# Moving the third-stage rank matmuls, counting and placement of the routed-expert dispatch into the start of the expert loop on the tensor and vector engines

A Trainium2 kernel in raw Bass, reviewed for correctness before it was run.

## The reference

~~~python
import numpy as np
import jax
import jax.numpy as jnp
def _softmax(x, axis=-1):
    return jax.nn.softmax(x, axis=axis)
def _gelu(x):
    return jax.nn.gelu(x, approximate=True)
def _silu(x):
    return jax.nn.silu(x)
def _sigmoid(x):
    return jax.nn.sigmoid(x)
def _layernorm(x, axis=-1, eps=1e-05):
    m = jnp.mean(x, axis=axis, keepdims=True)
    v = jnp.var(x, axis=axis, keepdims=True)
    return (x - m) / jnp.sqrt(v + eps)
def _scatter_add(tgt, idx, src, axis=0):
    return tgt.at[idx].add(src)
def _segment_sum(src, seg, n):
    return jax.ops.segment_sum(src, seg, n)
kernel_name = 'mk_flamingo_gated_d1_seqx_r4_eba8a0'
def setup_inputs(seed: int=0):
    np.random.seed(seed)
    _w = jnp.asarray
    def _rec_inputs():
        import jax
        import jax.numpy as jnp
        _rk = jax.random.key(seed)
        x = -0.0005207 + 1.001 * jax.random.normal(jax.random.fold_in(_rk, 1), (2, 1024, 256), jnp.float32)
        _lenS = 1024 - jax.random.randint(jax.random.fold_in(_rk, 7), (2,), 0, max(1, 1024 // 4) + 1, jnp.int32)
        _lenS2 = 77 - jax.random.randint(jax.random.fold_in(_rk, 8), (2,), 0, max(1, 77 // 4) + 1, jnp.int32)
        _ctx_1024P = jax.random.normal(jax.random.fold_in(_rk, 11), (2, 16, 256), jnp.float32)
        _ctx_1024c = jax.random.dirichlet(jax.random.fold_in(_rk, 511), 0.3 * jnp.ones((16,), jnp.float32), (2, 77))
        _ctx_1024t = jnp.einsum('bsk,bkd->bsd', _ctx_1024c, _ctx_1024P)
        _ctx_1024t = _ctx_1024t * jax.lax.rsqrt(jnp.mean(jnp.square(_ctx_1024t)) + 1e-12) * 0.953939
        ctx_1024 = 4.13588e-05 + 0.999923 * (_ctx_1024t + 0.3 * jax.random.normal(jax.random.fold_in(_rk, 611), (2, 77, 256), jnp.float32))
        _g = jax.random.normal(jax.random.fold_in(_rk, 9001), (2, 1), jnp.float32)
        _g = jnp.sign(_g) * jnp.maximum(jnp.abs(_g), 1.0) + (_g == 0) * 1.0
        g_xattn = _g[0]
        g_ffn = _g[1]
        return (x, ctx_1024, g_xattn, g_ffn)
    x, ctx_1024, g_xattn, g_ffn = _rec_inputs()
    def _L0_xattn_setup():
        import jax, jax.numpy as jnp
        import numpy as np
        D_MODEL = 256
        N_HEADS = 16
        HEAD_DIM = D_MODEL // N_HEADS
        key = jax.random.key(seed)
        ks = jax.random.split(key, 10)
        B, Lq, Lkv = (4, 128, 512)
        s = 1.0 / np.sqrt(D_MODEL)
        return {'q': jax.random.normal(ks[0], (B, Lq, D_MODEL), jnp.float32), 'kv': jax.random.normal(ks[1], (B, Lkv, D_MODEL), jnp.float32), 'Wq': jax.random.normal(ks[2], (D_MODEL, D_MODEL), jnp.float32) * s, 'bq': jnp.zeros((D_MODEL,), jnp.float32), 'Wk': jax.random.normal(ks[3], (D_MODEL, D_MODEL), jnp.float32) * s, 'bk': jnp.zeros((D_MODEL,), jnp.float32), 'Wv': jax.random.normal(ks[4], (D_MODEL, D_MODEL), jnp.float32) * s, 'bv': jnp.zeros((D_MODEL,), jnp.float32), 'Wo': jax.random.normal(ks[5], (D_MODEL, D_MODEL), jnp.float32) * s, 'bo': jnp.zeros((D_MODEL,), jnp.float32)}
    _L0_xattn_all = _L0_xattn_setup()
    _L0_xattn_in = {k: v for k, v in _L0_xattn_all.items() if k in ('Wq', 'bq', 'Wk', 'bk', 'Wv', 'bv', 'Wo', 'bo')}
    del _L0_xattn_all
    def _L0_ffn_setup():
        import jax, jax.numpy as jnp
        import numpy as np
        D, H, E, K = (256, 256, 8, 2)
        def _moe(x, router_w, w_in, b_in, w_out, b_out):
            B, S, Dm = x.shape
            T = B * S
            x2 = x.reshape(T, Dm)
            logits = x2 @ router_w
            probs = jax.nn.softmax(logits, axis=-1)
            top_p, top_e = jax.lax.top_k(probs, K)
            flat_e = top_e.reshape(-1)
            flat_p = top_p.reshape(-1)
            tok = jnp.repeat(jnp.arange(T), K)
            order = jnp.argsort(flat_e)
            se, sp, st = (flat_e[order], flat_p[order], tok[order])
            xd = x2[st]
            N = xd.shape[0]
            h = jnp.zeros((N, H), x.dtype)
            for e in range(E):
                m = (se == e)[:, None]
                h = h + jnp.where(m, jax.nn.gelu(xd @ w_in[e] + b_in[e]), 0.0)
            y = jnp.zeros((N, Dm), x.dtype)
            for e in range(E):
                m = (se == e)[:, None]
                y = y + jnp.where(m, h @ w_out[e] + b_out[e], 0.0)
            y = y * sp[:, None]
            out = jnp.zeros((T, Dm), x.dtype).at[st].add(y)
            return out.reshape(B, S, Dm)
        key = jax.random.key(seed)
        ks = jax.random.split(key, 5)
        s = lambda k, shape, scale: jax.random.normal(k, shape, dtype=jnp.float32) * scale
        return {'input_batch': s(ks[0], (2, 128, D), 1.0), 'router_w': s(ks[1], (D, E), D ** (-0.5)), 'w_in': s(ks[2], (E, D, H), D ** (-0.5)), 'b_in': jnp.zeros((E, H), jnp.float32), 'w_out': s(ks[3], (E, H, D), H ** (-0.5)), 'b_out': jnp.zeros((E, D), jnp.float32)}
    _L0_ffn_all = _L0_ffn_setup()
    _L0_ffn_in = {k: v for k, v in _L0_ffn_all.items() if k in ('router_w', 'w_in', 'b_in', 'w_out', 'b_out')}
    del _L0_ffn_all
    return {'x': x, 'ctx_1024': ctx_1024, 'g_xattn': g_xattn, 'g_ffn': g_ffn, 'L0_xattn_Wq': _L0_xattn_in['Wq'], 'L0_xattn_bq': _L0_xattn_in['bq'], 'L0_xattn_Wk': _L0_xattn_in['Wk'], 'L0_xattn_bk': _L0_xattn_in['bk'], 'L0_xattn_Wv': _L0_xattn_in['Wv'], 'L0_xattn_bv': _L0_xattn_in['bv'], 'L0_xattn_Wo': _L0_xattn_in['Wo'], 'L0_xattn_bo': _L0_xattn_in['bo'], 'L0_ffn_router_w': _L0_ffn_in['router_w'], 'L0_ffn_w_in': _L0_ffn_in['w_in'], 'L0_ffn_b_in': _L0_ffn_in['b_in'], 'L0_ffn_w_out': _L0_ffn_in['w_out'], 'L0_ffn_b_out': _L0_ffn_in['b_out']}
def reference(x, ctx_1024, g_xattn, g_ffn, L0_xattn_Wq, L0_xattn_bq, L0_xattn_Wk, L0_xattn_bk, L0_xattn_Wv, L0_xattn_bv, L0_xattn_Wo, L0_xattn_bo, L0_ffn_router_w, L0_ffn_w_in, L0_ffn_b_in, L0_ffn_w_out, L0_ffn_b_out):
    import jax
    import jax.numpy as jnp
    def _L0_xattn_ref(q, kv, Wq, bq, Wk, bk, Wv, bv, Wo, bo):
        import jax, jax.numpy as jnp
        import numpy as np
        D_MODEL = 256
        N_HEADS = 16
        HEAD_DIM = D_MODEL // N_HEADS
        B, Lq, _ = q.shape
        Lkv = kv.shape[1]
        qh = (q @ Wq.T + bq).reshape(B, Lq, N_HEADS, HEAD_DIM)
        kh = (kv @ Wk.T + bk).reshape(B, Lkv, N_HEADS, HEAD_DIM)
        vh = (kv @ Wv.T + bv).reshape(B, Lkv, N_HEADS, HEAD_DIM)
        scale = 1.0 / np.sqrt(HEAD_DIM).astype(np.float32)
        scores = jnp.einsum('bqhd,bkhd->bhqk', qh, kh) * scale
        attn = jax.nn.softmax(scores, axis=-1)
        ctx = jnp.einsum('bhqk,bkhd->bqhd', attn, vh).reshape(B, Lq, D_MODEL)
        out = ctx @ Wo.T + bo
        return out
    def _L0_ffn_ref(input_batch, router_w, w_in, b_in, w_out, b_out):
        import jax, jax.numpy as jnp
        import numpy as np
        D, H, E, K = (256, 256, 8, 2)
        def _moe(x, router_w, w_in, b_in, w_out, b_out):
            B, S, Dm = x.shape
            T = B * S
            x2 = x.reshape(T, Dm)
            logits = x2 @ router_w
            probs = jax.nn.softmax(logits, axis=-1)
            top_p, top_e = jax.lax.top_k(probs, K)
            flat_e = top_e.reshape(-1)
            flat_p = top_p.reshape(-1)
            tok = jnp.repeat(jnp.arange(T), K)
            order = jnp.argsort(flat_e)
            se, sp, st = (flat_e[order], flat_p[order], tok[order])
            xd = x2[st]
            N = xd.shape[0]
            h = jnp.zeros((N, H), x.dtype)
            for e in range(E):
                m = (se == e)[:, None]
                h = h + jnp.where(m, jax.nn.gelu(xd @ w_in[e] + b_in[e]), 0.0)
            y = jnp.zeros((N, Dm), x.dtype)
            for e in range(E):
                m = (se == e)[:, None]
                y = y + jnp.where(m, h @ w_out[e] + b_out[e], 0.0)
            y = y * sp[:, None]
            out = jnp.zeros((T, Dm), x.dtype).at[st].add(y)
            return out.reshape(B, S, Dm)
        return _moe(input_batch, router_w, w_in, b_in, w_out, b_out)
    x = x + jnp.tanh(g_xattn[0]) * _L0_xattn_ref(_layernorm(x, axis=-1), ctx_1024, L0_xattn_Wq, L0_xattn_bq, L0_xattn_Wk, L0_xattn_bk, L0_xattn_Wv, L0_xattn_bv, L0_xattn_Wo, L0_xattn_bo)
    x = x + jnp.tanh(g_ffn[0]) * _L0_ffn_ref(_layernorm(x, axis=-1), L0_ffn_router_w, L0_ffn_w_in, L0_ffn_b_in, L0_ffn_w_out, L0_ffn_b_out)
    return x
_drawn_inputs = setup_inputs
def setup_inputs(seed=0):
    import zlib
    import numpy as np
    out = dict(_drawn_inputs(seed))
    spreads = {'L0_xattn_bq': (0.0, 0.268),
     'L0_xattn_bk': (0.0, 0.8),
     'L0_xattn_bv': (0.0, 0.1),
     'L0_xattn_bo': (0.0, 0.1),
     'L0_ffn_b_in': (0.0, 0.315),
     'L0_ffn_b_out': (0.0, 0.1)}
    factors = {}
    for name, (base, spread) in spreads.items():
        noise = np.random.default_rng([zlib.crc32(name.encode()), seed]).standard_normal(out[name].shape)
        drawn = base * np.exp(spread * noise) if base else spread * noise
        out[name] = jnp.asarray(drawn.astype(out[name].dtype))
    for name, factor in factors.items():
        out[name] = (out[name] * factor).astype(out[name].dtype)
    return out
~~~

## The kernel before

This version passed the check below.

Parts that the change does not touch are left out, as marked.

~~~python
from contextlib import ExitStack
import numpy as np
import concourse.bass as bass
from concourse import mybir
F32 = mybir.dt.float32
F32R = mybir.dt.float32r
F16 = mybir.dt.float16
I32 = mybir.dt.int32
U32 = mybir.dt.uint32
ALU = mybir.AluOpType
ACT = mybir.ActivationFunctionType
AX_X = mybir.AxisListType.X
P = 128
BATCH, SEQ, D = 2, 1024, 256
KV, NH, DH = 77, 16, 16
E, TOPK = 8, 2
TOK = BATCH * SEQ
TILES = TOK // P
BLK = 4
BLOCKS = TILES // BLK
BN = BLK * P
HH = NH // 2
LAST = 2 * BLOCKS - 1
HALF = HH * KV
CH = 5
XP = 3
REST = 2 * KV - P
PAD = 32 - REST
HT = TILES // BATCH
STAGES = [(0, 8), (8, 12), (12, 16)]
SIZE = [t1 - t0 for t0, t1 in STAGES]
GT = [12, 4]
PAIRS = TOK * TOPK
ALL = (PAIRS - E) // P + E
UPTO = [(SIZE[0] * P * TOPK - E) // P + E, ((SIZE[0] + SIZE[1]) * P * TOPK - E) // P + E, ALL]
Q = TOPK * HT
SEGS = 4 * E
PACK = 8
WORDS = -(-ALL // PACK)
LIST = WORDS * PACK
XRING = 12
W = D + 1
XL = 8
REP = 12
YU = 5
YZ = 3
YC_AT = UPTO[0] + 9
COMBINE_AT = UPTO[0] + 7
YRING = 16
EPS = 1e-5
RUNS = [(0, PACK), (PACK, ALL)]
AFTER = {"count": 0, "place": 0, "experts_1": 1, "gates": 16}
def constants():
    p = np.arange(P)
    parts = {
        "ident": np.eye(P),
        "tri": (p[:, None] < p[None, :]),
        "mask_k": (p[:, None] // DH == np.arange(HH)[None, :]),
        "parity": np.stack([p // DH % 2 == s for s in range(2)], 1),
        "mask_kr": ((p[:, None] // 32 == p[None, :] // 32) & (p[:, None] // DH % 2 == 1)
                    & (p[None, :] % 32 >= PAD)),
        "mask_vm": (p[:, None] < KV) == (np.arange(32)[None, :] < DH),
        "mask_vr": ((p[:, None] // 32 == p[None, :] // 32) & (p[None, :] % 32 >= DH)
                    & (p[:, None] % 32 >= PAD)),
        "iota_t": np.broadcast_to(np.arange(LIST), (P, LIST)),
        "iota_e8": np.broadcast_to(np.arange(E) - E, (P, E)),
        "not_first_8": np.broadcast_to(np.arange(E * 8) % 8 != 0, (P, E * 8)),
        "not_first_4": np.broadcast_to(np.arange(E * 4) % 4 != 0, (P, E * 4)),
        "ones_s": np.ones((P, SEGS)),
        "step": np.broadcast_to(np.where(np.arange(SEGS) % E < E - 1, 1, 1 - E) * (np.arange(SEGS) < SEGS - 1),
                                (P, SEGS)),
        "bits": np.broadcast_to(float(E) ** (np.arange(LIST) % PACK), (P, LIST)),
        "out_row": p[:, None] + P * np.arange(TOPK * TILES)[None, :],
        "ones_a": np.broadcast_to(((p == 0) | (p == 64))[:, None], (P, P)),
        "ones_b": np.broadcast_to(((p == 32) | (p == 96))[:, None], (P, P)),
        "sel": np.stack([np.concatenate(
            [p[:, None] % 32 == 2 * h + (p[None, :] >= KV),
             (p[:, None] == p[None, :] // 32 * 32 + 2 * h + 1) & (p[None, :] % 32 >= PAD)], 1)
            for h in range(2)], 1),
    }
    place, cols, at = {}, [], 0
    for name, a in parts.items():
        a = np.asarray(a, np.float32).reshape(P, -1)
        place[name] = (at, at + a.shape[1])
        at += a.shape[1]
        cols.append(a)
    return np.ascontiguousarray(np.concatenate(cols, 1)), place
def empty_slots():
    t = np.zeros((ALL * P, W), np.float32)
    t[:, D] = PAIRS + np.arange(ALL * P)
    return t
def build(nc, a, place):
    ctx = ExitStack()
    with ctx:
        early, late = ExitStack(), ExitStack()
        def sb(name, shape, dt, st=ctx):
            return st.enter_context(nc.sbuf_tensor(name, shape, dt))
        def sem(name):
            return ctx.enter_context(nc.semaphore(name))
        n_small = place["sel"][0]
        x_sb = sb("x_sb", [P, TILES, D], F32)
        cst = sb("cst", [P, n_small], F32)
        gates_in = sb("gates_in", [P, 2], F32)
        tg = sb("tg", [P, 2], F32)
        w_hi = [sb(f"w{n}_hi", [P, E * 2 * D], F32R) for n in ("in", "out")]
        w_lo = [sb(f"w{n}_lo", [P, E * 2 * D], F32R) for n in ("in", "out")]
        btab = sb("btab", [P, E * D], F32R)
        ones_a = sb("ones_a", [P, P], F32R)
        ones_b = sb("ones_b", [P, P], F32R)
        tri16 = sb("tri16", [P, 2, P], F16)
        lg = sb("lg", [P, TILES, E], F32)
        zT_hi = sb("zT_hi", [P, 2, BN], F32R)
        zT_lo = sb("zT_lo", [P, 2, BN], F32R)
        c_sb = sb("c_sb", [P, 2, BN], F32)
        cT_hi = sb("cT_hi", [P, 2, BN], F32R)
        cT_lo = sb("cT_lo", [P, 2, BN], F32R)
        wo_hi = sb("wo_hi", [P, 2, D], F32R)
        wo_lo = sb("wo_lo", [P, 2, D], F32R)
        obias = sb("obias", [P, D], F32R)
        stage = sb("stage", [P, 2, 2 * D], F32)
        bcol = sb("bcol", [P, 6], F32)
        mx = sb("mx", [P, BLK, P], F32)
        st6 = sb("st6", [P, 2, BLK, 6], F32)
        mv = sb("mv", [P, 2, BLK, 2], F32)
        rstd = sb("rstd", [P, 2, BLK], F32)
        veps = sb("veps", [P, 2, BLK], F32)
        nm = sb("nm", [P, 2, BLK], F32)
        nb = sb("nb", [P, 2, BLK], F32)
        half = sb("half", [P, BLK], F32)
        z2T = sb("z2T", [P, 2, BN], F32)
        rw = sb("rw", [P, 2, E], F32)
        z2a = sb("z2a", [P, HT * W], F32)
        ptop = sb("ptop", [P, TOPK, TILES], F32)
        dst_i = sb("dst_i", [P, ALL], U32)
        pos_u = sb("pos_u", [P, len(STAGES), Q], U32)
        ex_i = sb("ex_i", [1, WORDS], I32)
        wq_hi = sb("wq_hi", [P, 2, D], F32R, early)
        wq_lo = sb("wq_lo", [P, 2, D], F32R, early)
        z_sb = sb("z_sb", [P, BLK, D], F32, early)
        kb_hi = [sb("kb_hi0", [P, 2, HALF], F32R, early)]
        kc_hi = [sb("kc_hi0", [P, 2, 2 * P], F32R, early)]
        kc_lo = [sb("kc_lo0", [P, 2, 2 * P], F32R, early)]
        kb_hi.append(sb("kb_hi1", [P, 2, HALF], F32R, early))
        kc_hi.append(sb("kc_hi1", [P, 2, 2 * P], F32R, early))
        kc_lo.append(sb("kc_lo1", [P, 2, 2 * P], F32R, early))
        sel = sb("sel", [P, 2, 2 * P], F32R, early)
        qT_hi = sb("qT_hi", [P, 3, BN], F32R, early)
# ... lines 148 to 213 left out
        def pair(name, n=2):
            return ctx.enter_context(nc.psum_tensor(name, [P, n, 512], F32))
        pG = pair("pG")
        pM = pair("pM")
        pA = pair("pA", 4)
        pS, pV = pA[:, 0:2, :], pA[:, 2:4, :]
        pZ2 = [pG, pM, pM, pG]
        pL = [pG, pG, pM, pG]
        pR = [pM, pS, pG]
        slots = nc.dram_tensor("slots", [ALL * P, W], F32, kind="Internal").ap()
        y_rows = nc.dram_tensor("y_rows", [PAIRS + ALL * P, D], F32, kind="Internal").ap()
# ... lines 225 to 260 left out
        def c(name):
            lo, hi = place[name]
            return cst[:, lo:hi]
        ident = c("ident")
# ... lines 265 to 289 left out
        def score_banks(n):
            return [pA[:, 0, :], pA[:, 1, :]] + ([pM[:, 0, :], pM[:, 1, :]] if n == LAST else
                                                 [pA[:, 2, :], pA[:, 3, :]])
        def den_bank(n):
            return pA[:, 1 if n == LAST else 3, :]
        def value_bank(n):
            return pM[:, 0, :] if n == LAST else pA[:, 2, :]
        def unit(blk, half):
            return (2 * blk + half) % 3
        block = ctx.enter_context(nc.Block())
        @block.sync
        def _(sp):
# ... lines 302 to 313 left out
            sp.dma_start(brow[0:1, :], a["bo"]).then_inc(s_brow, 16)
            sp.dma_start(gates_in[:], a["gates"]).then_inc(s_brow, 16)
            sp.dma_start(rw[:], a["router"].rearrange("(k p) e -> p k e", p=P)).then_inc(s_rw, 16)
            for b in range(2, BLOCKS):
# ... lines 318 to 383 left out
        def _(pool):
# ... lines 385 to 397 left out
            def split_weights(u0, u1):
                for u in range(u0, u1):
                    e, which = u // 2, u % 2
                    sl = slice(e * 2 * D, (e + 1) * 2 * D)
                    pool.wait_ge(s_stage[u % 2], 16 * (u // 2 + 1))
                    link(nc.gpsimd.tensor_copy(w_hi[which][:, sl], stage[:, u % 2, :]))
                    nc.gpsimd.tensor_tensor(w_lo[which][:, sl], stage[:, u % 2, :],
                                            w_hi[which][:, sl].bitcast(F32),
                                            ALU.subtract).then_inc(stage_used, 1)
            nc.gpsimd.memset(z2a[:, 0:BLK * D], 0.0).then_inc(bst_zero, 1)
# ... lines 408 to 512 left out
        def _(act):
# ... lines 514 to 549 left out
            def exp(b, s):
# ... lines 551 to 555 left out
                n = 1 if t == 2 else 2
                banks = pM[:] if 2 * b + h == LAST and t == 1 else pA[:, 2 * t % 4:2 * t % 4 + n, :]
                nc.scalar.activation(prob[:, at:at + n * BN].rearrange("p (a n) -> p a n", n=BN), banks,
                                     ACT.Exp).then_inc(exp_done, 1)
# ... lines 560 to 722 left out
        def _(dve):
# ... lines 724 to 892 left out
            def gates_end(n):
# ... lines 894 to 898 left out
                link(nc.vector.tensor_tensor(ptop[:, 1, t0:t1], ptop[:, 0, t0:t1], gd[:, t0:t1, E], ALU.mult))
            def count(n):
                s = SIZE[n]
                ps = pR[n][:, 1, :]
# ... lines 903 to 919 left out
            def count_first():
                got = count(0)
                nc.vector.tensor_copy(total[:], got)
                nc.vector.tensor_copy(nt_i[:, 0:E], got)
# ... lines 924 to 934 left out
            def count_second():
                link(nc.vector.tensor_tensor(tot2[:], total[:], count(1), ALU.add))
                ceil_tiles(tot2[:], 2 * E)
                link(nc.vector.tensor_tensor(seg[:, 2 * E:3 * E], nt[:, 2 * E:3 * E], nt[:, E:2 * E], ALU.subtract))
                segments(3 * E)
            def room_left():
                new = seg[:, 2 * E:3 * E]
                nc.vector.tensor_tensor(lead2[:], starts[:, 2 * E:3 * E], nt[:, E:2 * E], ALU.subtract)
# ... lines 943 to 951 left out
                link(nc.vector.scalar_tensor_tensor(out=up[:, 1, :], in0=lead2[:], scalar=float(P), in1=tot2[:],
                                                    op0=ALU.mult, op1=ALU.add))
            def count_third():
                link(nc.vector.tensor_tensor(tot3[:], tot2[:], count(2), ALU.add))
                ceil_tiles(tot3[:], 0)
                link(nc.vector.tensor_tensor(seg[:, 3 * E:SEGS], nt[:, 0:E], nt[:, 2 * E:3 * E], ALU.subtract))
                segments(SEGS)
            def place_pairs(n):
                s = SIZE[n]
                b_ = by_e(base, n)
# ... lines 962 to 974 left out
                                                    in1=jump[:].unsqueeze(1).broadcast_to(over),
                                                    op0=ALU.mult, op1=ALU.mult))
                link(nc.vector.tensor_tensor(p_, p_, g_, ALU.add))
                for k, hot in enumerate((m1, m2)):
                    last = nc.vector.tensor_tensor(seli[:, k * s:(k + 1) * s, :], p_, hot[:, 0:s, :], ALU.mult)
                link(last)
                link(nc.vector.tensor_reduce(pos[:, 0:TOPK * s], seli[:, 0:TOPK * s, :], AX_X, ALU.add))
                nc.vector.tensor_copy(pos_u[:, n, 0:TOPK * s], pos[:, 0:TOPK * s]).then_inc(pos_ready, 1)
            def experts(n, parts=range(4)):
                j0, j1 = ((0, PACK), (PACK, LIST))[n]
                segs = (E, SEGS)[n]
                over = [1, j1 - j0, segs]
                l_, f_ = le[:, j0:j1, 0:segs], ex_f[:, j0:j1]
                words = (j1 - j0) // PACK
                if 0 in parts:
                    link(nc.vector.tensor_tensor(l_, c("iota_t")[0:1, j0:j1].unsqueeze(2).broadcast_to(over),
                                                 ends[0:1, 0:segs].unsqueeze(1).broadcast_to(over), ALU.is_ge))
                if 1 in parts and n == 1:
                    link(nc.vector.tensor_tensor(l_, l_, c("step")[0:1, :].unsqueeze(1).broadcast_to(over), ALU.mult))
                if 2 in parts:
                    link(nc.vector.tensor_reduce(f_, l_, AX_X, ALU.add))
                if 3 in parts:
                    link(nc.vector.scalar_tensor_tensor(out=f_, in0=f_, scalar=float(E - 1),
                                                        in1=c("bits")[0:1, j0:j1], op0=ALU.min, op1=ALU.mult))
                    link(nc.vector.tensor_reduce(word[:, 0:words], f_.rearrange("p (a b) -> p a b", b=PACK), AX_X,
                                                 ALU.add))
                    nc.vector.tensor_copy(ex_i[:, n:n + words], word[:, 0:words]).then_inc(ex_ready, 1)
            for b in range(3):
                if b == 0:
                    reduce_max(0, 1, 0)
                    reduce_max(0, 1, 1)
                    split_z(1)
                    reduce_max(0, 1, 2)
                    reduce_max(0, 1, 3)
                    refine(0, 0)
                    stats1(2)
                elif b == 1:
                    split_c(0, 0)
                    split_c(0, 1)
                    stats1(3)
                    split_z(2)
                    residual(0)
                    stats2(0)
                    refine(1, 0)
                else:
                    residual(1)
                    stats2(1)
                    split_z(3)
                    refine(2, 0)
                normalise_attention(b, 0)
                split_q(b + 1, 0)
                if b == 2:
                    split_q(b + 1, 1)
                reduce_max(b + 1, 0, 0)
                reduce_max(b + 1, 0, 1)
                if b < 2:
                    split_q(b + 1, 1)
                reduce_max(b + 1, 0, 2)
                reduce_max(b + 1, 0, 3)
                if b:
                    split_c(b, 0)
                refine(b, 1)
                reduce_max(b + 1, 1, 0)
                normalise_attention(b, 1)
                reduce_max(b + 1, 1, 1)
                if b:
                    split_c(b, 1)
                    take_logits(b - 1)
                reduce_max(b + 1, 1, 2)
                reduce_max(b + 1, 1, 3)
                if b == 0:
                    output_bias()
            choose(0, 0)
            choose(0, 1)
            count_first()
            place_pairs(0)
            residual(2)
            refine(3, 0)
            normalise_attention(3, 0)
            stats2_ln(2)
            refine(3, 1)
            normalise_attention(3, 1)
            refine_std(2)
            split_c(3, 0)
            split_c(3, 1)
            experts(0)
            residual(3)
            stats2_ln(3)
            take_logits(2)
            refine_std(3)
            choose(1, 0)
            choose(1, 1)
            gates_start(0)
            count_second()
            place_pairs(1)
            room_left()
            take_logits(3)
            choose(2, 0)
            choose(2, 1)
            def x_low(j):
                dve.wait_ge(x_hi, j + 1)
                nc.vector.tensor_tensor(xT_lo[:, j % 2, :], pS[:, 0, 0:D], xT_hi[:, j % 2, :].bitcast(F32),
                                        ALU.subtract).then_inc(x_lo, 1)
                nc.vector.tensor_copy(dst_i[:, j:j + 1], xg[:, j % XRING, D:W]).then_inc(dst_ready, 1)
            def h_low(j):
                dve.wait_ge(h_hi, j + 1)
                nc.vector.tensor_tensor(hT_lo[:, j % 2, :], pS[:, 1, 0:D], hT_hi[:, j % 2, :].bitcast(F32),
                                        ALU.subtract).then_inc(h_lo, 1)
            def combine(u, k):
                if k == 0:
                    dve.wait_ge(s_yc[u], 16 * TOPK)
                else:
                    dve.wait_ge(combined, u + 1)
                for t in (2 * u, 2 * u + 1):
                    last = nc.vector.scalar_tensor_tensor(
                        out=x_sb[:, t, :], in0=y_of(k, u)[:, t - 2 * u, :], scalar=ptop[:, k, t:t + 1],
                        in1=x_sb[:, t, :], op0=ALU.mult, op1=ALU.add)
                last.then_inc((combined, out_ready)[k], 1)
            for j, (j0, j1) in [(j, run) for run in RUNS for j in range(run[0], run[1] + 2)]:
                if j == j0:
                    x_low(j)
                    x_low(j + 1)
                if j0 + 1 <= j <= j1:
                    h_low(j - 1)
                if j + 2 < j1:
                    x_low(j + 2)
                if j == AFTER["count"]:
                    count_third()
                if j == AFTER["place"]:
                    place_pairs(2)
                if AFTER["experts_1"] <= j < AFTER["experts_1"] + 4:
                    experts(1, (j - AFTER["experts_1"],))
                if j == AFTER["gates"]:
                    gates_end(0)
                    gates_start(1)
                if COMBINE_AT <= j < COMBINE_AT + SIZE[0]:
                    combine((j - COMBINE_AT) // 2, (j - COMBINE_AT) % 2)
            for at in range(SIZE[0], GT[0]):
                combine(at // 2, at % 2)
            gates_end(1)
            for i in range(GT[1]):
                t = GT[0] + i
                dve.wait_ge(s_last[i], 16 * TOPK)
                link(nc.vector.scalar_tensor_tensor(out=x_sb[:, t, :], in0=last_y(0, i), scalar=ptop[:, 0, t:t + 1],
                                                    in1=x_sb[:, t, :], op0=ALU.mult, op1=ALU.add))
                nc.vector.scalar_tensor_tensor(out=x_sb[:, t, :], in0=last_y(1, i), scalar=ptop[:, 1, t:t + 1],
                                               in1=x_sb[:, t, :], op0=ALU.mult, op1=ALU.add).then_inc(last_ready, 1)
        @block.tensor
        def _(pe):
            def product(out, pairs, extra=None):
                for n, (l, r) in enumerate(pairs):
                    last = nc.tensor.matmul(out, l, r, start=(n == 0), stop=(n == len(pairs) - 1))
                return last
            pe.wait_ge(warm_ready, 1)
            for _ in range(8):
                nc.tensor.matmul(pG[:, 0, :], zT_hi[:, 0, 0:P], zT_hi[:, 0, :], start=True, stop=True)
            banks = [pG[:, 0, :], pG[:, 1, :], pM[:, 0, :], pM[:, 1, :]]
            for i in range(8):
                r = slice(i % 4 * 32, (i % 4 + 1) * 32)
                nc.tensor.matmul(banks[i % 4][0:KV, :], zT_hi[r, 0, 0:KV], zT_hi[r, 0, :], start=True, stop=True)
            zf = zT_hi[:].bitcast(F32)
            for i in range(8):
                r = slice(i % 4 * 32, (i % 4 + 1) * 32)
                nc.tensor.matmul(pG[r, 0, :], zf[0:KV, 0, 0:32], zf[0:KV, 0, :], start=True, stop=True,
                                 tile_position=(0, 32 * (i % 4)))
            pe.wait_ge(s_ctx, 16)
            pe.wait_ge(s_wk, 16)
            for h in range(2):
                product(pS[:, h, 0:2 * KV], [(wk_sb[:, k, h * P:(h + 1) * P], ctxT[:, k, :])
                                             for k in range(2)]).then_inc(k_ps, 1)
            def keep_busy(out, w, n):
                for _ in range(n):
                    nc.tensor.matmul(out, w[:, 0:P], w[:, 0:BN], start=True, stop=True)
            wq_flat = wq_hi[:].rearrange("p k n -> p (k n)")
            wo_flat = wo_hi[:].rearrange("p k n -> p (k n)")
            def transpose_z(b):
                pe.wait_ge(z_ready, b + 1)
                if b == 0:
                    pe.wait_ge(s_cst, 16)
                else:
                    pe.wait_ge(m_ready, maxima(b - 1, 0))
                for k in range(2):
                    for i in range(BLK):
                        last = nc.tensor.transpose(pz(b)[:, k, i * P:(i + 1) * P],
                                                   z_sb[:, i, k * P:(k + 1) * P], ident)
                    last.then_inc(zT_ps, 1)
            def make_q(b, h):
                pe.wait_ge(z_lo, 2 * b + 2)
                if b == 0:
                    pe.wait_ge(wq_ready, 1)
                elif b >= 2:
                    pe.wait_ge(x1_ready, b - 1)
                cols = slice(h * P, (h + 1) * P)
                product(pG[:, h, :], [(w[:, k, cols], z[:, k, :]) for k in range(2) for w, z in
                                      ((wq_hi, zT_hi), (wq_hi, zT_lo), (wq_lo, zT_hi))]).then_inc(q_ps, 1)
            def head_scores(b, h, i):
                n = 8 * b + 4 * h + i
                if i == 0:
                    pe.wait_ge(q_hi, 2 * b + h + 1)
                    if b < 2:
                        pe.wait_ge(kh_ready, 2)
                    else:
                        pe.wait_ge(k1_ready, 10)
                if b >= 1 and h == 0 and i == 0:
                    pe.wait_ge(*((m_ready, 2), (z_lo, 6), (z2T_ready, 2))[b - 1])
                for g in range(2):
                    if n >= 1:
                        pe.wait_ge(sm_red, 2 * n + g - 1)
                    nc.tensor.matmul(pM[:, g, 0:4 * KV], qT_hi[:, unit(b, h), i * P:(i + 1) * P],
                                     kb_hi[b // 2][:, h, g * 4 * KV:(g + 1) * 4 * KV],
                                     start=True, stop=True).then_inc(sm_ps, 1)
            def transpose_max(b, h):
                pe.wait_ge(sm_red, 16 * b + 8 * (h + 1))
                dst = pM
                if b == 0 and h == 0:
                    pe.wait_ge(q_lo, 2)
                    dst = pG
                for i in range(BLK):
                    last = nc.tensor.transpose(dst[:, 0, i * P:(i + 1) * P], mx[:, i, :], ident)
                last.then_inc(mT_ps, 1)
            def score_terms(b, h):
                u, kb = unit(b, h), b // 2
                return [(kc_hi[kb][:, h, :], qT_hi[:, u, :]), (kc_hi[kb][:, h, :], qT_lo[:, u, :]),
                        (kc_lo[kb][:, h, :], qT_hi[:, u, :]), (sel[:, h, :], m_sb[:, m_slot(b, h), :])]
            def scores(b, h):
# ... lines 1200 to 1218 left out
            def scores_rest(b, h):
                pe.wait_ge(exp_done, XP * (2 * b + h) + 1)
                product(pA[:, 0, :], [(left[:, P:2 * P], right) for left, right in score_terms(b, h)]).then_inc(s_ps, 1)
            def denominators(b, h):
                pe.wait_ge(exp_done, XP * (2 * b + h) + 2)
# ... lines 1224 to 1272 left out
            def logits(b):
# ... lines 1274 to 1282 left out
                last.then_inc(lg_ps, 1)
            def ranks(n):
                pe.wait_ge(m_done, n + 1)
                if n == 0:
# ... lines 1287 to 1309 left out
            make_v(2)
            keep_busy(pS[:, 0, :], wq_flat, 5)
            head_scores(0, 0, 1)
            make_v(3)
            head_scores(0, 0, 2)
            head_scores(0, 0, 3)
            keep_busy(pS[:, 0, :], wq_flat, 3)
            transpose_max(0, 0)
            def output_bias():
                pe.wait_ge(s_wo, 16)
                pe.wait_ge(s_bias, 16)
                pe.wait_ge(q_lo, 4)
                product(pG[0:1, 0, 0:D], [(bcol[:, 4 + k:5 + k], stage[:, 1, k * D:(k + 1) * D])
                                          for k in range(2)]).then_inc(bo_ps, 1)
            for b in range(3):
                scores(b, 0)
                transpose_z(b + 1)
                if b == 0:
                    head_scores(0, 1, 0)
                scores_rest(b, 0)
                if b == 1:
                    project(0, 1)
                    project(0, 0)
                if b == 0:
                    head_scores(0, 1, 1)
                denominators(b, 0)
                if b == 0:
                    head_scores(0, 1, 2)
                denominators_rest(b, 0)
                if b == 0:
                    head_scores(0, 1, 3)
                values(b, 0)
                values_rest(b, 0)
                if b == 0:
                    transpose_max(0, 1)
                make_q(b + 1, 0)
                make_q(b + 1, 1)
                if b == 2:
                    transpose_z2(1)
                scores(b, 1)
                head_scores(b + 1, 0, 0)
                scores_rest(b, 1)
                head_scores(b + 1, 0, 1)
                denominators(b, 1)
                head_scores(b + 1, 0, 2)
                denominators_rest(b, 1)
                head_scores(b + 1, 0, 3)
                if b == 1:
                    transpose_z2(0)
                values(b, 1)
                head_scores(b + 1, 1, 0)
                values_rest(b, 1)
                if b:
                    logits(b - 1)
                    head_scores(b + 1, 1, 1)
                    head_scores(b + 1, 1, 2)
                    project(b, 1)
                    head_scores(b + 1, 1, 3)
                    project(b, 0)
                else:
                    head_scores(b + 1, 1, 1)
                    keep_busy(pA[:, 0, :], wq_flat, 2)
                    output_bias()
                    head_scores(b + 1, 1, 2)
                    keep_busy(pA[:, 0, :], wq_flat, 3)
                    head_scores(b + 1, 1, 3)
                    keep_busy(pA[:, 0, :], wq_flat, 3)
                transpose_max(b + 1, 1)
            scores(3, 0)
            ranks(0)
            scores_rest(3, 0)
            denominators(3, 0)
            pe.wait_ge(rank_taken, 1)
            scores(3, 1)
            denominators_rest(3, 0)
            values(3, 0)
            scores_rest(3, 1)
            values_rest(3, 0)
            denominators(3, 1)
            denominators_rest(3, 1)
            values(3, 1)
            values_rest(3, 1)
            pe.wait_ge(x1_ready, 3)
            keep_busy(pG[:, 0, :], wo_flat, 10)
            project(3, 1)
            project(3, 0)
            transpose_z2(2)
            logits(2)
            pe.wait_ge(stage_used, 2 * E)
            pe.wait_ge(bst_used, 2)
            keep_busy(pA[:, 3, :], w_hi[0], 8)
            ranks(1)
            transpose_z2(3)
            keep_busy(pA[:, 3, :], w_hi[0], 4)
            logits(3)
            keep_busy(pA[:, 3, :], w_hi[0], 16)
            ranks(2)
            def transpose_x(j):
                pe.wait_ge(s_xl[j % XL], 16 * (j // XL + 1))
                if j >= 1:
                    pe.wait_ge(x_lo, j)
                else:
                    pe.wait_ge(exp_done, 2 * XP * BLOCKS)
                for k in range(2):
                    last = nc.tensor.transpose(pS[:, 0, k * P:(k + 1) * P],
                                               xg[:, j % XRING, k * P:(k + 1) * P], ident)
                last.then_inc(xT_ps, 1)
            def layer(out, hi, lo, w, e, ones):
                pairs = [(ones[:], btab[:, bass.ds(e * D, D)])]
                for k in range(2):
                    w_h = w_hi[w][:, bass.ds(e * 2 * D + k * D, D)]
                    w_l = w_lo[w][:, bass.ds(e * 2 * D + k * D, D)]
                    cols = slice(k * P, (k + 1) * P)
                    pairs += [(hi[:, cols], w_h), (lo[:, cols], w_h), (hi[:, cols], w_l)]
                return product(out, pairs)
            def first(j, e):
                pe.wait_ge(x_lo, j + 1)
                if j == 0:
                    pe.wait_ge(lg_ready, 3)
                if j >= 2:
                    pe.wait_ge(h_ready, j - 1)
                layer(pM[:, j % 2, 0:D], xT_hi[:, j % 2, :], xT_lo[:, j % 2, :], 0, e,
                      ones_a).then_inc(h_ps, 1)
            def transpose_h(j):
                pe.wait_ge(h_ready, j + 1)
                if j == 0:
                    pe.wait_ge(rank_taken, 2)
                if j == 1:
                    keep_busy(pM[:, 1, :], w_hi[0], 4)
                if j >= 1:
                    pe.wait_ge(h_lo, j)
                for k in range(2):
                    last = nc.tensor.transpose(pS[:, 1, k * P:(k + 1) * P],
                                               h_sb[:, j % 2, k * P:(k + 1) * P], ident)
                last.then_inc(hT_ps, 1)
            def second(j, e):
                pe.wait_ge(h_lo, j + 1)
                if j >= 2:
                    pe.wait_ge(y_ready, j - 1)
                if j == 0:
                    pe.wait_ge(normed, 2 * BLOCKS)
                layer(pV[:, j % 2, 0:D], hT_hi[:, j % 2, :], hT_lo[:, j % 2, :], 1, e,
                      ones_b).then_inc(y_ps, 1)
            expert = {}
            for j, (j0, j1) in [(j, run) for run in RUNS for j in range(run[0], run[1] + 2)]:
                if j == j0:
                    if j == PACK:
                        keep_busy(pG[:, 0, :], w_hi[0], 6)
                    transpose_x(j)
                    keep_busy(pG[:, 0, :], w_hi[0], 3)
                    transpose_x(j + 1)
                    keep_busy(pG[:, 0, :], w_hi[0], 2)
                if j < j1:
                    if j in (0, PACK):
                        pe.wait_ge(ex_ready, j // PACK + 1)
                    if j % PACK == 0:
                        at = j // PACK
                        packed = nc.tensor.value_load(ex_i[0:1, at:at + 1], min_val=0, max_val=E ** PACK - 1)
                    expert[j] = (packed >> (3 * (j % PACK))) & (E - 1)
                    first(j, expert[j])
                if j0 + 1 <= j <= j1:
                    transpose_h(j - 1)
                if j + 2 < j1:
                    transpose_x(j + 2)
                if j >= j0 + 2:
                    second(j - 2, expert[j - 2])
def kernel(**inputs):
    import concourse.bacc as _bacc
    from concourse.bass_utils import run_bass_kernel_spmd as _run
    def rows(name, *shape):
        return np.ascontiguousarray(np.asarray(inputs[name]).reshape(shape))
    def turned(name):
        return np.ascontiguousarray(np.asarray(inputs[name]).T)
    const, place = constants()
    g = [np.asarray(inputs[n]).reshape(1, 1) for n in ("g_xattn", "g_ffn")]
    arrays = {
        "x": rows("x", TOK, D),
        "ctx_t": np.ascontiguousarray(np.asarray(inputs["ctx_1024"]).reshape(BATCH * KV, D).T),
        "wq_t": turned("L0_xattn_Wq"), "wk_t": turned("L0_xattn_Wk"),
        "wv_t": turned("L0_xattn_Wv"), "wo_t": turned("L0_xattn_Wo"),
        "bcol": np.ascontiguousarray(np.concatenate(
            [np.asarray(inputs[f"L0_xattn_b{n}"]).reshape(2, P) for n in "qkv"]).T),
        "bo": rows("L0_xattn_bo", 1, D),
        "gates": np.ascontiguousarray(np.tile(np.concatenate(g, 1), (P, 1))),
        "router": rows("L0_ffn_router_w", D, E),
        "w_in": rows("L0_ffn_w_in", E, D, D), "w_out": rows("L0_ffn_w_out", E, D, D),
        "b_in": rows("L0_ffn_b_in", 1, E * D), "b_out": rows("L0_ffn_b_out", 1, E * D),
        "const": const, "empty": empty_slots(),
    }
    nc = _bacc.Bacc("TRN2", target_bir_lowering=False, num_devices=1)
    aps = {n: nc.dram_tensor(f"in_{n}", v.shape, mybir.dt.from_np(v.dtype), kind="ExternalInput").ap()
           for n, v in arrays.items()}
    aps["out"] = nc.dram_tensor("out_0", (TOK, D), F32, kind="ExternalOutput").ap()
    build(nc, aps, place)
    r = _run(nc, [{f"in_{n}": v for n, v in arrays.items()}], core_ids=[0])
    return r.results[0]["out_0"].reshape(BATCH, SEQ, D)
~~~

## The change

The change shortens the wait between the last router logits and the first expert tile. The tensor engine now transposes the first two gathered token tiles before it issues the rank matmuls of the third stage, so it no longer idles through sixteen filler matmuls. The vector engine does `room_left()` after the last expert choice. It then runs `count_third()` and `place_pairs(2)` right after the first two `x_low` splits, so the third scatter starts earlier.

~~~diff
--- before.py
+++ after.py
@@ -48,9 +48,9 @@
 COMBINE_AT = UPTO[0] + 7
 YRING = 16
 EPS = 1e-5
 RUNS = [(0, PACK), (PACK, ALL)]
-AFTER = {"count": 0, "place": 0, "experts_1": 1, "gates": 16}
+AFTER = {"experts_1": 1, "gates": 16}
 def constants():
     p = np.arange(P)
     parts = {
         "ident": np.eye(P),
@@ -1066,12 +1066,12 @@
             choose(1, 1)
             gates_start(0)
             count_second()
             place_pairs(1)
-            room_left()
             take_logits(3)
             choose(2, 0)
             choose(2, 1)
+            room_left()
             def x_low(j):
                 dve.wait_ge(x_hi, j + 1)
                 nc.vector.tensor_tensor(xT_lo[:, j % 2, :], pS[:, 0, 0:D], xT_hi[:, j % 2, :].bitcast(F32),
                                         ALU.subtract).then_inc(x_lo, 1)
@@ -1093,16 +1093,15 @@
             for j, (j0, j1) in [(j, run) for run in RUNS for j in range(run[0], run[1] + 2)]:
                 if j == j0:
                     x_low(j)
                     x_low(j + 1)
+                    if j == 0:
+                        count_third()
+                        place_pairs(2)
                 if j0 + 1 <= j <= j1:
                     h_low(j - 1)
                 if j + 2 < j1:
                     x_low(j + 2)
-                if j == AFTER["count"]:
-                    count_third()
-                if j == AFTER["place"]:
-                    place_pairs(2)
                 if AFTER["experts_1"] <= j < AFTER["experts_1"] + 4:
                     experts(1, (j - AFTER["experts_1"],))
                 if j == AFTER["gates"]:
                     gates_end(0)
@@ -1401,10 +1400,9 @@
             ranks(1)
             transpose_z2(3)
             keep_busy(pA[:, 3, :], w_hi[0], 4)
             logits(3)
-            keep_busy(pA[:, 3, :], w_hi[0], 16)
-            ranks(2)
+            keep_busy(pA[:, 3, :], w_hi[0], 6)
             def transpose_x(j):
                 pe.wait_ge(s_xl[j % XL], 16 * (j // XL + 1))
                 if j >= 1:
                     pe.wait_ge(x_lo, j)
@@ -1457,8 +1455,10 @@
                         keep_busy(pG[:, 0, :], w_hi[0], 6)
                     transpose_x(j)
                     keep_busy(pG[:, 0, :], w_hi[0], 3)
                     transpose_x(j + 1)
+                    if j == 0:
+                        ranks(2)
                     keep_busy(pG[:, 0, :], w_hi[0], 2)
                 if j < j1:
                     if j in (0, PACK):
                         pe.wait_ge(ex_ready, j // PACK + 1)
~~~

## The check

The check is the build for the chip, then a run in the instruction-level simulator with its race detector on. The run must end, and the outputs must be finite and agree with the reference within bounds. The ways it can end:

A. it passes
B. a data race: two accesses to the same memory (SBUF, PSUM or DRAM) that nothing orders, a PSUM bank conflict among them
C. a semaphore race: a wait that different increments can meet, or an increment or clear that is not ordered with a wait and can change what the wait sees
D. deadlock or hang: instructions wait on each other for ever, whether the build finds the cycle, the simulator stops, or the run times out
E. NaN or inf turns up in an output or on the way
F. wrong values: finite, but they differ from the reference by more than the check allows
G. a read of memory that was never written or still holds another tile's data, or an access out of bounds
H. the build refuses the kernel: no space, an operand or instruction that the hardware rules do not allow, or a check of the builder such as low-precision accumulation
I. the chip stops the program with an error

## The review, before the run

**Deadlock.** The DVE now runs `choose(2, *)`, `room_left`, `x_low(0)`, `x_low(1)`, `count_third`, `place_pairs(2)`, `x_low(2)`. The PE runs `transpose_x(0)`, `transpose_x(1)`, `ranks(2)`, `first(0)`, `transpose_x(2)`.
- `transpose_x(1)` waits for `x_lo` 1, which `x_low(0)` gives.
- `ranks(2)` waits for `m_done` 3, which is given before `x_low(0)`.
- `count_third` needs `ranks(2)`, which precedes everything on the PE that waits on later DVE work. There is no cycle.
- The loads of tiles 0 to 2 cannot need the third `pos_ready`, because the old order already ran `x_low(2)` before `place_pairs(2)`.

**Semaphore counts.** Nothing is added or removed. `rank_taken`, `pos_ready`, `m_done` and `x_lo` keep their per-engine order.

**`room_left` moved.** It reads `seg`, `starts` and `tot2` from `count_second`, and `nt[:, E:2*E]`, and it still precedes `count_third`, which rewrites `nt[:, 0:E]` and later segments. It writes `lead2` and `up`. The visible lines share no scratch with `choose`, though some of its body is not shown.

**Banks pS and pM.** `transpose_x(0)` writes `pS[:, 0, ...]`, and `exp_done` 24 closes the last score reads there. The rank result of stage 1 sits in `pS[:, 1, :]`, and `transpose_h(0)` waits for `rank_taken` 2. `first(0)` writes `pM[:, 0, 0:D]` after `lg_ready` 3, which covers `take_logits(2)`.

**Bank pG, bank 1.** `count` reads `pR[n][:, 1, :]`, so the rank result of stage 2 is in `pG[:, 1, :]`. The fillers use `pG[:, 0, :]`, so they do not overwrite it.

**Bank pG, bank 0: the place that deserves the least trust.** `pL = [pG, pG, pM, pG]` puts the logits of block 3 in pG, and DVE `take_logits(3)` reads them.
- Before the change, the next PE write to pG after `logits(3)` was `ranks(2)`. Its `pe.wait_ge(m_done, n + 1)` needs `choose(2, *)`, which follows `take_logits(3)` on the DVE. That wait also protected the later `keep_busy(pG[:, 0, :], w_hi[0], 3)`.
- Now the PE runs `logits(3)`, six fillers into `pA[:, 3, :]`, `transpose_x(0)`, and then those three fillers into `pG[:, 0, :]`.
- `transpose_x(0)` waits only on `s_xl[0]` and `exp_done`. The load needs the stage-0 scatter, placed by `place_pairs(0)` long before. The exponentials belong to attention. Neither implies `lg_ready` 4 or `m_done` 3.
- The first wait that implies the logits are taken is `x_lo` 1 in `transpose_x(1)`, one step after those fillers. The two fillers after `ranks(2)` are safe.
- The reads of `transpose_z2(3)` from pG should be closed, since `logits(3)` needs the copied `z2T`.

The remaining question is which bank `logits` writes, because its body is not shown. Two signs point to bank 0. `first` takes its `lg_ready` wait at `j == 0`, the trip that writes `pM[:, 0, 0:D]`. The block loop issues `logits(b - 1)`, then `project(b, 1)`, and only later `project(b, 0)`, which gives bank 0 the longest time to be read.

If the logits are in bank 0, a 512-column filler write and a DVE read of the same bytes are unordered. The Trainium skill's page "PSUM — Partial Sum Buffer" says a TensorE write and a VectorE access to one bank and quadrant at the same time are a collision, whether or not the bytes overlap. The filler would also replace the logits if it ran first, but the race detector should report the pair before any comparison. If the logits are in bank 1, everything is ordered and the change passes.

**Numerics and shapes.** The arithmetic is unchanged.

Chances: A 22%, B 69%, C 1%, D 2%, E 1%, F 4%, G 0.5%, H 0.5%, I 0%.

Forecast: B

## The result

The version failed with a data race.

~~~text
PsumBankConflict: PSUM bank conflict (core 0): DVE READ(pG) and the earlier PE WRITE(pG) both use PSUM bank 0, partitions 0-31, and nothing orders them: the earlier instruction is PE instruction #671 and engine DVE is only synchronized with PE instructions through #660. Two engines may not access one 2048-byte PSUM bank within the same 32-partition quadrant at the same time, reads included and whether or not their bytes overlap (here partitions 0-127 on PE and 0-127 on DVE): the bank is one single-ported RAM per partition and the hardware does not arbitrate. On trn2 the NEFF runs to completion and NRT reports TRAINIUM_NC_ERROR_TYPE_PSUM_COLLISION (NRT_EXEC_COMPLETED_WITH_ERR, code 1004), a colliding read can return corrupted data and a colliding Activation or DVE write is mostly dropped; measured for every pairing of a PE write, an Activation read or write and a DVE read or write in one block, clean across quadrants and across banks. Order the two with a semaphore wait, or put them on different banks. (neuron-cc's scheduler fences such pairs, in a pass concourse does not run; Tile serializes the accesses to each PSUM bank.)
Prior Instruction I-3325 :  PE Matmult out=[dt.float32@pG_set:[[1024, 128], [1, 512]]] in=[dt.float32r@win_hi_set:[[4096, 128], [1, 512]], dt.float32r@win_hi_set:[[4096, 128], [1, 128]]] start_tensor_calc=True stop_tensor_calc=True tile_size=(128, 128) tile_position=(0, 0) 
Current Instruction I-2083 : DVE TensorCopy wait:S[lg_ps]>=4 out=[dt.float32@lg_set+96:[[128, 128], [1, 32]]] in=[dt.float32@pG_set:[[1024, 128], [96, 4], [1, 8]]]  update:S[lg_ready]++1
~~~

## The repair

A later version passed the same check. Against the failing version:

~~~diff
--- before.py
+++ after.py
@@ -1447,24 +1447,25 @@
                 if j == 0:
                     pe.wait_ge(normed, 2 * BLOCKS)
                 layer(pV[:, j % 2, 0:D], hT_hi[:, j % 2, :], hT_lo[:, j % 2, :], 1, e,
                       ones_b).then_inc(y_ps, 1)
             expert = {}
             for j, (j0, j1) in [(j, run) for run in RUNS for j in range(run[0], run[1] + 2)]:
                 if j == j0:
                     if j == PACK:
                         keep_busy(pG[:, 0, :], w_hi[0], 6)
+                    free = pG[:, 0, :] if j else pA[:, 3, :]
                     transpose_x(j)
-                    keep_busy(pG[:, 0, :], w_hi[0], 3)
+                    keep_busy(free, w_hi[0], 3)
                     transpose_x(j + 1)
                     if j == 0:
                         ranks(2)
-                    keep_busy(pG[:, 0, :], w_hi[0], 2)
+                    keep_busy(free, w_hi[0], 2)
                 if j < j1:
                     if j in (0, PACK):
                         pe.wait_ge(ex_ready, j // PACK + 1)
                     if j % PACK == 0:
                         at = j // PACK
                         packed = nc.tensor.value_load(ex_i[0:1, at:at + 1], min_val=0, max_val=E ** PACK - 1)
                     expert[j] = (packed >> (3 * (j % PACK))) & (E - 1)
                     first(j, expert[j])
                 if j0 + 1 <= j <= j1:
~~~

## Which parts matter

Each of these was run through the same check:

- only the part of the repair at lines 1456 to 1457 (from `transpose_x(j)`) of the failing version: passed the check

## Why

**The fault.** The PE code now runs these steps in order, trip `j == 0` being the first of the expert loop:

- `logits(3)`
- `keep_busy(pA[:, 3, :], w_hi[0], 6)`
- `transpose_x(0)`
- `keep_busy(pG[:, 0, :], w_hi[0], 3)`
- `transpose_x(1)`
- `ranks(2)`

The DVE reads the block-3 logits in `take_logits(3)`. `pL = [pG, pG, pM, pG]` puts them in pG.

The tool settles the bank. The reader is a DVE TensorCopy that waits for `lg_ps` to reach 4. It writes `lg_set+96`, which is tile 12 at 8 values per tile, the first tile of block 3. It reads pG from offset 0 with step 96, so it reads bank 0. The writer is a PE matmul of 512 columns into pG from offset 0, with both operands from the start of `win_hi_set`. That is a `keep_busy(pG[:, 0, :], w_hi[0], ...)` filler.

**Why nothing orders the two.** The DVE's wait on `lg_ps` covers the PE only through `logits(3)`. In the other direction, `transpose_x(0)` waits on `s_xl[0]` and on `exp_done`, and neither says that the logits have been read. The first wait that does say so is `x_lo` 1 in `transpose_x(1)`, because `x_low(0)` follows `take_logits(3)` on the DVE. That wait comes one step after the three fillers.

The numbers fit. From #660 to #671 is eleven instructions: six fillers into pA, two transposes and three fillers into pG. This count assumes that #660 is the last instruction of `logits(3)` and that waits are not numbered. The PE cannot pass `transpose_x(1)` at that point, so the third filler is the last pG write it could have made.

**What the old order supplied.** `ranks(2)` stood between `logits(3)` and every later filler into pG. Its `pe.wait_ge(m_done, n + 1)` asks for 3. The increment of `m_done` is in lines left out; taken as given by `choose(2, ...)`, which follows `take_logits(3)`, it protected those fillers too. Moving `ranks(2)` past the first of them removed that order.

**The repair.** On trip 0, `free = pG[:, 0, :] if j else pA[:, 3, :]` sends the three fillers after `transpose_x(0)` into pA bank 3. Filler matmuls already went there just before, and no line shown reads their results. The run of parts decides: the change at lines 1456 to 1457 alone passed. It is a cure, since the PE no longer touches pG between `logits(3)` and a wait that covers the read.

The same substitution in the two fillers after `ranks(2)` is not needed. By then the PE has passed `x_lo` 1. Those fillers write bank 0, while the stage-2 rank result that the DVE reads next from pG is in bank 1.

The DVE half of the change (`room_left`, `count_third`, `place_pairs(2)`) stays as it was in the passing repair, so it is not at fault. The cut from sixteen fillers to six also stays.

**Not settled.** Putting a wait such as `pe.wait_ge(lg_ready, 4)` before the first pG fillers should also order the pair; not run. No comparison of the failing version's output values is shown.

## On a chip

It would do harm on a chip whenever the two overlap in time: the Trainium skill's page "PSUM — Partial Sum Buffer" says that a TensorE write and a VectorE read of one bank and quadrant collide, that the run ends with status 1004, and that the read mostly returns wrong data. Even without overlap, a filler that runs first writes with `start=True` over all 512 columns of the bank, so by the code the DVE would take filler products for the logits. How often the timing would bring this about is not shown.

## The review in hindsight

The forecast and the place were right. The step that decided it was asking what had kept the fillers off pG before the change, and finding that `pe.wait_ge(m_done, n + 1)` in `ranks(2)` had done so as a side effect. Walking the PE's waits from `logits(3)` to `transpose_x(1)` then showed that none before `x_lo` 1 implies `take_logits(3)`.

One argument for the bank was weak. The review took "the trip that writes `pM[:, 0, 0:D]`" as a sign that the logits are in bank 0. The `lg_ready` 3 wait at `j == 0` stands before every later `first` in PE order, so it protects `pM[:, 1, 0:D]` equally and does not settle the bank. The order of `project(b, 1)` and `project(b, 0)` is also only suggestive. The body of `logits` was in lines left out, and the review rightly kept the bank as a condition; the tool message, with its read at pG offset 0, settled it.

## What to carry to other kernels

When an instruction with a semaphore wait moves later, list everything that stood behind it on that engine, because each of those instructions may have relied on the wait. Include matmuls whose results nobody reads: a filler still writes its PSUM bank, and it needs the same order against the bank's readers as real work. For each filler, check that no other engine can still be reading or writing its bank, or is still to read data held there, or that a wait before the filler proves the last such access done.
